# A change to a kernel

A Trainium2 kernel in raw Bass. Each change is traced through the code before it is run; then its result is given, and at the end why.

## The inputs

The reference program's inputs, by name, type and shape:

~~~text
x: float32 [6250, 64]
src: int32 [200000]
dst: int32 [200000]
edge_attr_64: float32 [200000, 64]
edge_weight1: float32 [200000, 1]
L0_gnn_Wa: float32 [64, 64]
L0_gnn_att_w: float32 [128, 1]
L0_gnn_Wg: float32 [64, 64]
L0_gnn_gate_w: float32 [192, 1]
L1_gnn_eng: float32 [64]
L1_gnn_enb: float32 [64]
L1_gnn_eW1: float32 [64, 256]
L1_gnn_eb1: float32 [256]
L1_gnn_eW2: float32 [256, 64]
L1_gnn_eb2: float32 [64]
L1_gnn_Wq: float32 [3, 64, 64]
L1_gnn_bq: float32 [3, 64]
L1_gnn_Wkn: float32 [3, 64, 64]
L1_gnn_bkn: float32 [3, 64]
L1_gnn_Wke: float32 [3, 64, 64]
L1_gnn_bke: float32 [3, 64]
L1_gnn_Wvn: float32 [3, 64, 64]
L1_gnn_bvn: float32 [3, 64]
L1_gnn_Wve: float32 [3, 64, 64]
L1_gnn_bve: float32 [3, 64]
L1_gnn_Wself: float32 [3, 64, 64]
L1_gnn_bself: float32 [3, 64]
L1_gnn_Wih: float32 [3, 64, 64]
L1_gnn_bih: float32 [3, 64]
L1_gnn_Whh: float32 [3, 64, 64]
L1_gnn_bhh: float32 [3, 64]
L1_gnn_Wout: float32 [3, 64, 64]
L1_gnn_bout: float32 [3, 64]
L1_gnn_n1g: float32 [3, 64]
L1_gnn_n1b: float32 [3, 64]
L1_gnn_n2g: float32 [3, 64]
L1_gnn_n2b: float32 [3, 64]
L1_gnn_mW1: float32 [3, 64, 256]
L1_gnn_mb1: float32 [3, 256]
L1_gnn_mW2: float32 [3, 256, 64]
L1_gnn_mb2: float32 [3, 64]
L1_gnn_ng: float32 [64]
L1_gnn_nb: float32 [64]
~~~

## The kernel

This version passes the check below. Parts that the changes do not touch are left out, as marked.

~~~python
import concourse.bass as bass
from concourse import mybir
from contextlib import ExitStack
P = 128
N = 6250
E = 200000
D = 64
H = 8
HD = D // H
L = 3
HID = 4 * D
C = 56
NCH = 28
T = C * NCH
EP = P * T
NT = 49
NPR = (NT + 1) // 2
NP = 2 * NPR * P
NW = NPR * P
TG = 7
NG = NT // TG
GN = TG * P
BLK = [(512 * k, min(512, NW - 512 * k)) for k in range(-(-NW // 512))]
NB = len(BLK)
PAIRS = C // 2
PT = C // 8
BIG = 1e30
# ... lines 28 to 31 left out
HX = H * (C + 1)
CX = C + 1
HV = HD + 1
W0 = 2 * D + 3
SCALE = float(HD) ** -0.5
NWIN = 17
BL = T // NT
NTW, NLW = 19, 30
A_DVE = 3 * NB
B_PE, B_ACT, B_DVE = 11, 8, 5
HALVES = (range(0, 3), range(3, NB))
PD_RP, PD_END = 6, 7
BSELF, BIH, BHH, BOUT, MB2, N1G, N1B, N2G, N2B, NGC, NBC = range(11)
def after(steps, step, k):
    half = HALVES[0] if k in HALVES[0] else HALVES[1]
    return steps * half.start + step * len(half) + k - half.start + 1
def build(nc, A, out):
    f32, bf16, i32 = mybir.dt.float32, mybir.dt.bfloat16, mybir.dt.int32
    ALU, ACT, AX = mybir.AluOpType, mybir.ActivationFunctionType, mybir.AxisListType
    IND = bass.IndirectOffsetOnAxis
    ctx = ExitStack()
    def dram(name, shape, dt=f32):
        return nc.dram_tensor(name, shape, dt, kind="Internal").ap()
# ... lines 55 to 62 left out
    xTd = dram("xTd", (P, NW))
# ... lines 64 to 66 left out
    def chunk_rows(t, width, c):
        return t[0:EP, :].rearrange("(p t) w -> p (t w)", p=P)[:, bass.ds(c * (C * width), C * width)]
    src_pt = A["src"].rearrange("(p t) -> p t", p=P)
    ew_pt = A["edge_weight1"].rearrange("(p t) o -> p (t o)", p=P)
    with ctx:
        def sbx(stack):
            return lambda name, shape, dt=f32: stack.enter_context(nc.sbuf_tensor(name, shape, dt))
        def sem(name):
            return ctx.enter_context(nc.semaphore(name))
        sb = sbx(ctx)
        ident = sb("ident", [P, P])
# ... lines 78 to 90 left out
        MX = sb("MX", [P, V1])
        MXT = sb("MXT", [V1, P])
        MT = sb("MT", [V1, P])
        VT = sb("VT", [V1, P])
# ... lines 95 to 97 left out
        FMT = sb("FMT", [D, 2, P])
# ... lines 99 to 101 left out
        Wkvp = sb("Wkvp", [P, 4 * D])
# ... lines 103 to 105 left out
        mW2s = sb("mW2s", [P, 2, 2, P])
        mb1c = sb("mb1c", [P, 2])
        bqkv = sb("bqkv", [P, 5, D])
        cb = sb("cb", [P, 12])
        bgc = sb("bgc", [P, 1])
        bkv = sb("bkv", [P, 2, D])
        PS = ctx.enter_context(nc.psum_tensor("PS", [P, 8, 512], f32))
# ... lines 113 to 124 left out
        waits_sp, waits_pool, waits_pe = sem("waits_sp"), sem("waits_pool"), sem("waits_pe")
# ... lines 126 to 136 left out
        ln_ready = sem("ln_ready")
# ... lines 138 to 149 left out
        l_t = sem("l_t")
        a_x, a_pe, a_dve, a_act, h_out = (sem(n) for n in ("a_x", "a_pe", "a_dve", "a_act", "h_out"))
# ... lines 152 to 160 left out
        kv_ready = sem("kv_ready")
# ... lines 162 to 168 left out
        b_x, b_pe, b_dve, b_act, b_out = (sem(n) for n in ("b_x", "b_pe", "b_dve", "b_act", "b_out"))
        c_x, c_pe, c_dve, c_act, c_out = (sem(n) for n in ("c_x", "c_pe", "c_dve", "c_act", "c_out"))
# ... lines 171 to 205 left out
        SY = S0[:, 0:R0 * CX].rearrange("p (r x) -> p r x", x=CX)
# ... lines 207 to 212 left out
        OHW = NT + P
# ... lines 214 to 219 left out
        blocks = S0f[:, 5000:5000 + T].bitcast(i32).rearrange("p (j b) -> p j b", b=BL)
# ... lines 221 to 223 left out
        def eview(n):
            at[0] += n
            return eaf[:, at[0] - n:at[0]]
# ... lines 227 to 270 left out
        QQ = sb("QQ", [P, C * D + D * CX])
        PX = sb("PX", [P, C * D])
        SX = sb("SX", [P, R1, CX])
        S1 = sb("S1", [P, C, R1])
        EA = sb("EA", [P, 2, PAIRS, P])
# ... lines 276 to 279 left out
        nX, nH, nB2, nB3 = (G1f[:, k * NW:(k + 1) * NW] for k in range(4))
# ... lines 281 to 284 left out
        PR = PX[:, 0:C * D].rearrange("p (c d) -> p c d", d=D)
# ... lines 286 to 289 left out
        nag = PRf[:, 0:2 * NPR * D]
        rows1 = Q1f[:, 0:NT * R1].rearrange("p (t w) -> p t w", t=NT)
        rden = Q1f[:, 4000:4000 + NT * H].rearrange("p (t h) -> p t h", t=NT)
        HIDDEN = (nH, nB2, nB3, nB4)
        nkv = [Q1f[:, 4608 + 1024 * k:4608 + 1024 * (k + 1)] for k in range(2)]
        def kv_of(b):
            return PS[:, b:b + 2, :].rearrange("p k (t w) -> p (k t) w", w=2 * D)
        def hold(eng, passed, s, value):
            eng.wait_ge(s, value)
            eng.sem_inc(passed, 1)
        block = ctx.enter_context(nc.Block())
        @block.sync
        def _(sp):
            def load_features(g):
                sp.dma_start(xg[:, :, :], A["x"][bass.ds(g * GN, GN), :].rearrange("(t p) d -> p t d", p=P)).then_inc(n0_x, 16)
# ... lines 305 to 319 left out
            def col(l, j, name, s):
                for q in range(2):
                    sp.dma_start(cb[q * D:(q + 1) * D, j:j + 1], A[name][bass.ds(l, 1), :].rearrange("o d -> d o"),
                                 allow_slow_non_contiguous=True).then_inc(s, 16)
            def mat(l, dst, name, s, rows=slice(0, D)):
                sp.dma_start(dst, A[name][bass.ds(l, 1), rows, :].rearrange("o a b -> (o a) b")).then_inc(s, 16)
            def edge_weights(l):
                for q in range(2):
                    rows = slice(q * D, (q + 1) * D)
                    for j, name in enumerate(("Wke", "Wve")):
                        mat(l, Wkvp[rows, (2 * q + j) * D:(2 * q + j + 1) * D], name, l_t)
            def table_weights(l):
                for j, name in ((N1G, "n1g"), (N1B, "n1b")):
                    col(l, j, name, l_t)
                for q in range(2):
                    rows = slice(q * D, (q + 1) * D)
                    for j, name in enumerate(("Wq", "Wkn", "Wvn")):
                        mat(l, Wqkv[rows, (3 * q + j) * D:(3 * q + j + 1) * D], name, l_t)
                for j, name in enumerate(("bq", "bkn", "bvn", "bke", "bve")):
                    sp.dma_start(bqkv[:, j, :], A[name][bass.ds(l, 1), :].broadcast_to([P, D])).then_inc(l_t, 16)
# ... lines 340 to 351 left out
            def store_tables(g):
                sp.wait_ge(n0_act, 4 * g + 4)
                sp.dma_start(tab0[bass.ds(g * GN, GN), :].rearrange("(t p) w -> p t w", p=P), tg[:, :, 0:W0]).then_inc(n0_tab, 16)
# ... lines 355 to 369 left out
            def loads(c, u, index):
                if index:
                    sp.wait_ge(seen0, c + 1)
                    sp.dma_start(srcI[:, u, :], src_pt[:, bass.ds(c * C, C)]).then_inc(idx0[u], 16)
                sp.wait_ge(xe_free, c + 1)
                sp.dma_start(xe[:, u, :, :].rearrange("p c d -> p (c d)"), chunk_rows(A["edge_attr_64"], D, c)).then_inc(xe_in[u], 16)
                sp.wait_ge(done0, c + 1)
                sp.dma_start(ewC[:, u, :], ew_pt[:, bass.ds(c * C, C)]).then_inc(in0[u], 16)
                sp.dma_start(s2C[:, u, :], chunk_rows(s2exp, 1, c)).then_inc(in0[u], 16)
                sp.dma_start(chunk_rows(qexp, D, c).rearrange("p (k n) -> p k n", k=8),
                             zeros[:, :].unsqueeze(1).broadcast_to([P, 8, C * D // 8])).then_inc(zq, 16)
# ... lines 381 to 385 left out
            def store_fixed(st, R, o):
                hold(sp, waits_sp, f_dve, o * 5 + 5)
                sp.dma_start(st[EP + 1:EP + 1 + P, :], wfix[:, 0:R]).then_inc(f_put, 16)
            store_fixed(st0, R0, 0)
# ... lines 390 to 395 left out
            sp.wait_ge(ea_out, 16 * (NCH + 1))
            sp.dma_start(nX, x1Td[:, :]).then_inc(a_x, 16)
            sp.wait_ge(a_x, 16)
            with sp.Fori(0, L) as l:
                for j, name in ((BSELF, "bself"), (BIH, "bih"), (BHH, "bhh"), (BOUT, "bout"), (MB2, "mb2"),
                                (N2G, "n2g"), (N2B, "n2b")):
                    col(l, j, name, l_w)
# ... lines 403 to 409 left out
                for kh in range(2):
                    sp.dma_start(mb1c[:, kh:kh + 1], A["mb1"][bass.ds(l, 1), kh * P:(kh + 1) * P].rearrange("o d -> d o"),
                                 allow_slow_non_contiguous=True).then_inc(l_w, 16)
                sp.dma_start(xTd[:, :], nX).then_inc(h_out, 16)
                for k in range(NB):
                    hold(sp, waits_sp, a_dve, l * A_DVE + 2 * NB + k + 1)
                    c0, w = BLK[k]
                    sp.dma_start(tabkv[2 * c0:2 * (c0 + w), :].rearrange("(t p) w -> p t w", p=P),
                                 nkv[k % 2][:, 0:2 * w].rearrange("p (t w) -> p t w", w=2 * D)).then_inc(a_out[k % 2], 16)
                sp.dma_start(hTd[:, :], nH).then_inc(h_out, 16)
                sp.dma_start(tabq[:, :].rearrange("(t p) d -> p t d", p=P), q_all[:, :, :]).then_inc(q_dram, 16)
                def sources(c, u):
                    sp.wait_ge(seen1, l * NCH + c + 1)
                    sp.dma_start(srcI[:, u, :], src_pt[:, bass.ds(c * C, C)]).then_inc(idx1[u], 16)
                def queries(c):
                    sp.wait_ge(q_flat, l * NCH + c + 1)
                    sp.dma_start(QQ[:, 0:C * D], chunk_rows(qexp, D, c)).then_inc(q_in, 16)
                def features(c, u):
                    sp.wait_ge(done1, l * NCH + c + 1)
                    sp.dma_start(EA[:, u, :, :].rearrange("p a b -> p (a b)"),
                                 eaT[bass.ds(c, 1), :, :].rearrange("o p n -> (o p) n")).then_inc(ea_in[u], 16)
                hold(sp, waits_sp, h_out, (l + 1) * 32)
                for k in range(2):
                    hold(sp, waits_sp, a_out[k], (l + 1) * (16 * ((NB + 1 - k) // 2)))
                for u in range(2):
                    sources(u, u)
                    features(u, u)
                table_weights(l + 1)
                hold(sp, waits_sp, q_put, (l + 1) * (16 * NT))
                hold(sp, waits_sp, q_first, (l + 1) * 16)
                sp.dma_start(qexp[0:EP, :].rearrange("(p t) d -> p t d", p=P)[:, 0, :], qb[:, :]).then_inc(q_done, 16)
                hold(sp, waits_sp, q_done, (l + 1) * 16)
                for u in range(2):
                    queries(u)
# ... lines 444 to 449 left out
                sp.dma_start(nH, hTd[:, :]).then_inc(b_x, 16)
                sp.dma_start(nX, xTd[:, :]).then_inc(b_x, 16)
                edge_weights(l + 1)
                hold(sp, waits_sp, b_dve, (l + 1) * (B_DVE * NB) + 1)
            for q in range(2):
                for j, name in ((NGC, "ng"), (NBC, "nb")):
                    sp.dma_start(cb[q * D:(q + 1) * D, j:j + 1], A[name].unsqueeze(1), allow_slow_non_contiguous=True).then_inc(c_x, 16)
            sp.dma_start(nH, x1Td[:, :]).then_inc(c_x, 16)
            for k in range(NB):
                sp.wait_ge(c_dve, 4 * NB + k + 1)
                c0, w = BLK[k]
                sp.dma_start(out[2 * c0:2 * (c0 + w), :].rearrange("(t p) d -> p t d", p=P),
                             nag[:, c0:c0 + w].rearrange("p (t d) -> p t d", d=D)).then_inc(c_out, 16)
            sp.wait_ge(c_out, 16 * NB)
        @block.gpsimd
        def _(pool):
# ... lines 466 to 472 left out
            for first, w in ((0, NT), (NT, P)):
                last = nc.gpsimd.iota(rep[:, first * NT:(first + w) * NT].rearrange("p (w c) -> p w c", c=NT),
                                      [[1, w], [0, NT]], base=0, channel_multiplier=0, **exact)
            last.then_inc(pool_c, 1)
            def gathers(u, G, tab, got, steps=range(C)):
                for t in steps:
                    nc.gpsimd.indirect_dma_start(out=G[:, u, t, :], out_offset=None, in_=tab[:, :],
                                                 in_offset=IND(ap=srcI[:, u, t:t + 1], axis=0)).then_inc(got(t), 16)
# ... lines 481 to 494 left out
            nc.gpsimd.indirect_dma_start(out=rfix[:, 0:W0], out_offset=None, in_=tab0[:, :],
                                         in_offset=IND(ap=firstI[:, 0:1], axis=0)).then_inc(s2_first, 16)
            pool.wait_ge(idx0[1], 16)
            gathers(1, G0, tab0, lambda t: got0[1])
            with pool.Fori(1, NCH // 2) as i:
                for u in range(2):
                    pool.wait_ge(idx0[u], 16 * i + 16)
                    hold(pool, waits_pool, done0, 2 * i + u + 1)
                    for k in range(PT):
                        if k > 0:
                            hold(pool, waits_pool, m_pe, 28 * (2 * i + u - 1) + (4 * k - 3 if k > 1 else 0))
                        gathers(u, G0, tab0, lambda t: got0[u], range(8 * k, 8 * k + 8))
            def fix_and_fetch(st, R, o, outs, rows):
                for out_, stored in outs:
                    hold(pool, waits_pool, out_, stored)
                nc.gpsimd.indirect_dma_start(out=rfix[:, 0:R], out_offset=None, in_=st[:, :],
                                             in_offset=IND(ap=fixI[:, 0:1], axis=0)).then_inc(f_got, 16)
                hold(pool, waits_pool, f_put, o * 16 + 16)
                for j in range(NT):
                    nc.gpsimd.indirect_dma_start(out=rows[:, j, :], out_offset=None, in_=st[:, :],
                                                 in_offset=IND(ap=endI[:, j:j + 1], axis=0)).then_inc(rows_got[j // 8], 16)
            fix_and_fetch(st0, R0, 0, [(st0_out, 16 * (NCH + 1) + 16), (st0_pad, 32)], rows0)
            pool.wait_ge(st1_pad, 32)
            with pool.Fori(0, L) as l:
                for j in range(NT):
                    if j % 8 == 0:
                        hold(pool, waits_pool, a_dve, l * A_DVE + 2 * NB + j // 8 + 1)
                    nc.gpsimd.indirect_dma_start(out=qexp[:, :], out_offset=IND(ap=startI[:, j:j + 1], axis=0),
                                                 in_=q_all[:, j, :], in_offset=None).then_inc(q_put, 16)
                hold(pool, waits_pool, q_dram, l * 16 + 16)
                nc.gpsimd.indirect_dma_start(out=qb[:, :], out_offset=None, in_=tabq[:, :],
                                             in_offset=IND(ap=firstI[:, 0:1], axis=0)).then_inc(q_first, 16)
                for k in range(2):
                    hold(pool, waits_pool, a_out[k], (l + 1) * (16 * ((NB + 1 - k) // 2)))
                hold(pool, waits_pool, h_out, (l + 1) * 32)
                with pool.Fori(0, NCH // 2) as i:
                    for u in range(2):
                        c = 2 * i + u
                        pool.wait_ge(idx1[u], l * (NCH // 2 * 16) + i * 16 + 16)
                        hold(pool, waits_pool, done1, l * NCH + c + 1)
                        gathers(u, G1, tabkv, lambda t: got1[u][t // 8], range(C // 2))
                        hold(pool, waits_pool, kv_ready, (l * NCH + c) * PT + 1)
                        gathers(u, G1, tabkv, lambda t: got1[u][t // 8], range(C // 2, C))
                fix_and_fetch(st1, R1, l + 1, [(st1_out, (l + 1) * (16 * (NCH + 1)) + 16)], rows1)
        @block.tensor
        def _(pe):
# ... lines 541 to 543 left out
            for t in range(NT):
                last = mm(PS[0:NT, 7, 0:P], ohc[:, t, 0:NT], ohc[:, t, NT:OHW], start=(t == 0), stop=(t == NT - 1))
            last.then_inc(k_pe, 1)
            pe.wait_ge(w_in, 16 * NWIN)
            pe.wait_ge(p_dve, 2)
# ... lines 549 to 578 left out
            def turn(u, s):
                for j in range(4):
                    t = 8 * s + 2 * j
                    last = tr(PS[:, 0, j * P:(j + 1) * P], xe[:, u, t:t + 2, :].rearrange("p a d -> p (a d)"), ident[:, :])
                last.then_inc(m_pe, 1)
            def fix(V, o, maxes, fm):
                pe.wait_ge(f_dve, o * 5 + 1)
                if fm is not None:
                    tr(PS[0:D, 2, 0:P], fm, ident[:, :])
                tr(PS[0:V, 0, 0:P], MX[:, 0:V], ident[:, :])
                tr(PS[0:V, 1, 0:P], maxes, ident[:, :]).then_inc(f_pe, 1)
                pe.wait_ge(f_dve, o * 5 + 3)
                if fm is not None:
                    tr(PS[:, 5, 0:D], FMT[:, 1, :], ident[0:D, 0:D])
                tr(PS[:, 3, 0:V], sh[0:V, 0, :], ident[0:V, 0:V])
                tr(PS[:, 4, 0:V], sh[0:V, 1, :], ident[0:V, 0:V]).then_inc(f_pe, 1)
            def edges(c, u, ahead):
                pe.wait_ge(xn_ready, c + 1)
                turn(u, 0)
                for s in range(PT):
# ... lines 599 to 605 left out
                    for r in range(2):
                        pe.wait_ge(m_act, 42 * c + 6 * s + 3 + 2 * r)
                        for kh in range(2):
                            last = mm(PS[:, 5, :], W2p[:, kh, r, :], hid8[:, r, kh, :],
                                      start=(r == 0 and kh == 0), stop=(r == 1 and kh == 1))
                    last.then_inc(m_pe, 1)
                    if not ahead and s == PT - 3:
                        pe.wait_ge(m_act, 42 * c + 6 * s + 7)
# ... lines 614 to 620 left out
            for k in range(NB):
                c0, w = BLK[k]
                pe.wait_ge(u_dve, NB + 2 + k)
                for j in range(w // P):
                    m = c0 // P + j
                    last = tr(PS[:, k, j * P:(j + 1) * P], xn0p[:, m * P:(m + 1) * P], ident[:, :])
                last.then_inc(u_pe, 1)
            def per_block(step, done, sem_, base, first):
                for k in range(NB):
                    hold(pe, waits_pe, sem_, base + first + k + 1)
                    step(k, *BLK[k]).then_inc(done, 1)
            def means(src):
                return lambda k, c0, w: mm(PS[:, k, 0:w], onesD[:, :], src[:, c0:c0 + w], start=True, stop=True)
            pe.wait_ge(a_x, 16)
            with pe.Fori(0, L) as l:
                hold(pe, waits_pe, l_t, (l + 1) * (16 * NTW))
                hold(pe, waits_pe, b_dve, l * (B_DVE * NB) + 1)
                for k in range(NB):
                    means(nX)(k, *BLK[k]).then_inc(a_pe, 1)
                per_block(means(nB3), a_pe, a_act, l * (2 * NB), 0)
                for k in range(NB):
                    c0, w = BLK[k]
                    hold(pe, waits_pe, a_dve, l * A_DVE + NB + k + 1)
                    if k == 0:
                        hold(pe, waits_pe, a_act, (l + 1) * (2 * NB))
                    if k >= 2:
                        hold(pe, waits_pe, a_dve, l * A_DVE + 2 * NB + k - 1)
                    for j in range(w // P):
                        last = mm(PS[:, 4 * (k % 2) + j, 0:6 * D], nH[:, c0 + j * P:c0 + (j + 1) * P], Wqkv[:, :], start=True, stop=True)
                    last.then_inc(a_pe, 1)
                with pe.Fori(0, NCH // 2) as i:
                    for u in range(2):
                        n = l * NCH + 2 * i + u
                        pe.wait_ge(ea_in[u], l * (NCH // 2 * 16) + i * 16 + 16)
                        for s in range(PT):
                            b = 2 * ((u * PT + s) % 3)
                            free = 2 if u == 0 and s < 2 else 1
                            pe.wait_ge(kv_used, n * PT + s + free)
                            for j in range(4):
                                last = mm(PS[:, b + j // 2, 2 * P * (j % 2):2 * P * (j % 2) + 2 * P], EA[:, u, 4 * s + j, :], Wkvp[:, :],
                                          start=True, stop=True)
                            last.then_inc(kv_ready, 1)
                fix(V1, l + 1, lastc[:, H:R1], None)
                hold(pe, waits_pe, l_w, (l + 1) * (16 * NLW))
                B = l * (B_DVE * NB) + 1
                def turned(k, c0, w):
                    for j in range(w // P):
                        last = tr(PS[:, k, j * P:(j + 1) * P], nag[:, c0 + j * P:c0 + (j + 1) * P], ident[:, :])
                    return last
                def gates(k, c0, w):
                    mm(PS[:, k, 0:w], Wn[:, 1, :], nB2[:, c0:c0 + w], start=True, stop=False)
                    return mm(PS[:, k, 0:w], Wn[:, 2, :], nH[:, c0:c0 + w], start=False, stop=True)
                def product(i, src):
                    return lambda k, c0, w: mm(PS[:, k, 0:w], Wn[:, i, :], src[:, c0:c0 + w], start=True, stop=True)
                def hidden(kh, q):
                    return lambda k, c0, w: mm(PS[:, k, 0:w], mW1s[:, q, kh * P:(kh + 1) * P], nB5[:, c0:c0 + w], start=True, stop=True)
                def folded(k, c0, w):
                    for n, src in enumerate(HIDDEN):
                        last = mm(PS[:, k, 0:w], mW2s[:, n // 2, n % 2, :], src[:, c0:c0 + w], start=(n == 0), stop=(n == 3))
                    return last
                A_ = l * (B_ACT * NB)
                def on(half, step, sem_, base, steps, awaited):
                    for k in half:
                        hold(pe, waits_pe, sem_, base + after(steps, awaited, k))
                        step(k, *BLK[k]).then_inc(b_pe, 1)
                for half in HALVES:
                    for k in half:
                        hold(pe, waits_pe, sums_ready, l * NB + k + 1)
                        turned(k, *BLK[k]).then_inc(b_pe, 1)
                    if half is HALVES[0]:
                        hold(pe, waits_pe, b_x, l * 32 + 32)
                    on(half, gates, b_act, A_, B_ACT, 0)
                    on(half, product(0, nH), b_act, A_, B_ACT, 1)
# ... lines 694 to 697 left out
                    for n in range(1, 4):
                        on(half, hidden(n // 2, n % 2), b_act, A_, B_ACT, 3 + n)
                    on(half, folded, b_act, A_, B_ACT, 7)
            pe.wait_ge(c_x, 80)
            for k in range(NB):
                means(nX)(k, *BLK[k]).then_inc(c_pe, 1)
            def tail(step, sem_, first):
                for k in range(NB):
                    pe.wait_ge(sem_, first + k + 1)
                    step(k, *BLK[k]).then_inc(c_pe, 1)
            def back(k, c0, w):
                for j in range(w // P):
                    last = tr(PS[:, k, j * P:(j + 1) * P], nB5[:, c0 + j * P:c0 + (j + 1) * P], ident[:, :])
                return last
# ... lines 712 to 716 left out
        def _(act):
# ... lines 718 to 729 left out
            def features(c, k):
                act.wait_ge(m_pe, 28 * c + k)
                f(xT8[:, :], PS[:, 0, :], ACT.Copy).then_inc(m_act, 1)
            def squares(c, u):
                act.wait_ge(cen_ready, c + 1)
                f(S0r[:, :, 0:D], xe[:, u, :, :], ACT.Square).then_inc(sq_ready, 1)
            def weights(c):
                act.wait_ge(d0_ready, c + 1)
                f(hold8f.rearrange("p (h x) -> p h x", x=CX), dd0[:, 0, :].unsqueeze(1).broadcast_to([P, 8, CX]), ACT.Exp)
                f(gain, dd0[:, 1, 1:CX], ACT.Exp).then_inc(e0_ready, 1)
            def roots(c):
                act.wait_ge(var_ready, c + 1)
                f(sd8[:, :], rs8[:, :], ACT.Sqrt, bias=epsc[:, 0:1], scale=1.0 / D).then_inc(sqrt_ready, 1)
            def fix_exp(V, o, scale):
                act.wait_ge(f_dve, o * 5 + 2)
                f(abE[0:V, :, :], ab[0:V, :, :], ACT.Exp, scale=scale).then_inc(f_act, 1)
                act.wait_ge(f_dve, o * 5 + 4)
                f(abE[:, :, 0:V], ab[:, :, 0:V], ACT.Exp, scale=scale).then_inc(f_act, 1)
            def last_states(c):
                half = [slice(0, C // 2), slice(C // 2, C)]
                act.wait_ge(st0_out, 16 * c + 16)
                act.wait_ge(done0, c + 3)
                f(S0r[:, half[0], :], SY[:, :, 1:1 + C // 2].rearrange("p r c -> p c r"), ACT.Copy).then_inc(s_half, 1)
                f(S0r[:, half[1], :], SY[:, :, 1 + C // 2:CX].rearrange("p r c -> p c r"), ACT.Copy).then_inc(s0_rows, 1)
                act.wait_ge(s_half, 1)
                act.dma_start(chunk_rows(st0, R0, c)[:, 0:C // 2 * R0], S0r[:, half[0], :].rearrange("p c w -> p (c w)")).then_inc(st0_out, 16)
                act.wait_ge(s0_rows, c + 2)
                act.dma_start(chunk_rows(st0, R0, c)[:, C // 2 * R0:C * R0], S0r[:, half[1], :].rearrange("p c w -> p (c w)")).then_inc(st0_out, 16)
# ... lines 758 to 803 left out
            for k in range(NB):
                c0, w = BLK[k]
                act.wait_ge(u_pe, k + 1)
                f(xT0[:, c0:c0 + w], PS[:, k, 0:w], ACT.Copy).then_inc(u_act, 1)
            def per_block(step, done, sem_, base, first):
                for k in range(NB):
                    act.wait_ge(sem_, base + first + k + 1)
                    step(k, *BLK[k]).then_inc(done, 1)
            def square(k, c0, w):
                return f(nB3[:, c0:c0 + w], nB5[:, c0:c0 + w], ACT.Square)
            def inverse_root(done, sem_, value, norm, blocks=range(NB)):
                for k in blocks:
                    c0, w = BLK[k]
                    act.wait_ge(sem_, value(k))
                    f(nB4[:, c0:c0 + w], PS[:, k, 0:w], ACT.Ln, bias=epsc[:, 0:1]).then_inc(ln_ready, 1)
                for k in blocks:
                    c0, w = BLK[k]
                    act.wait_ge(ln_ready, norm * NB + k + 1)
                    f(nB4[:, c0:c0 + w], nB4[:, c0:c0 + w], ACT.Exp, scale=-0.5).then_inc(done, 1)
            with act.Fori(0, L) as l:
                per_block(square, a_act, a_dve, l * A_DVE, 0)
                inverse_root(a_act, a_pe, lambda k: l * (3 * NB) + NB + k + 1, 2 * l)
                def query(n):
                    act.wait_ge(q_in, n * 16 + 16)
                    act.wait_ge(kv_used, n * PT + 3)
                    f(Qf[:, :, 1:CX], Q1.rearrange("p c d -> p d c"), ACT.Copy).then_inc(q_flat, 1)
# ... lines 830 to 859 left out
                P_ = l * (B_PE * NB)
                def on(half, step, sem_, base, steps, awaited):
                    for k in half:
                        act.wait_ge(sem_, base + after(steps, awaited, k))
                        step(k, *BLK[k]).then_inc(b_act, 1)
                for half in HALVES:
                    on(half, lambda k, c0, w: f(nB2[:, c0:c0 + w], PS[:, k, 0:w], ACT.Copy), b_pe, P_, B_PE, 0)
                    on(half, lambda k, c0, w: f(nB3[:, c0:c0 + w], PS[:, k, 0:w], ACT.Sigmoid, bias=bgc[:, 0:1]), b_pe, P_, B_PE, 1)
                    on(half, square, b_dve, l * (B_DVE * NB) + 1, B_DVE, 2)
                    inverse_root(b_act, b_pe, lambda k: P_ + after(B_PE, 5, k), 2 * l + 1, half)
                    for n in range(4):
                        on(half, lambda k, c0, w: f(HIDDEN[n][:, c0:c0 + w], PS[:, k, 0:w], ACT.Relu, bias=mb1c[:, n // 2:n // 2 + 1]),
                           b_pe, P_, B_PE, 6 + n)
            for n in range(2):
                per_block(square, c_act, c_dve, 0, 2 * n * NB)
                inverse_root(c_act, c_pe, lambda k: (2 * n + 1) * NB + k + 1, 2 * L + n)
        @block.vector
        def _(dve):
            v = nc.vector
# ... lines 879 to 881 left out
            def along(ap, shape):
                return ap.unsqueeze(len(shape) - 1).broadcast_to(shape)
# ... lines 884 to 1024 left out
            def centred(c, u, loaded):
                X = xe[:, u, :, :]
                dve.wait_ge(xe_in[u], loaded)
                red(mu8[:, :], X, AX.X, ALU.add)
                settle()
                ts(side, mu8[:, :], 1.0 / D, None, ALU.mult)
                settle()
                tt(X, X, along(side, [P, C, D]), ALU.subtract).then_inc(cen_ready, 1)
                settle()
            def scaled(c, u):
                X = xe[:, u, :, :]
                dve.wait_ge(sq_ready, c + 1)
                red(rs8[:, :], S0r[:, :, 0:D], AX.X, ALU.add).then_inc(var_ready, 1)
                dve.wait_ge(sqrt_ready, c + 1)
                v.reciprocal(side, sd8[:, :])
                settle()
                tt(X, X, along(side, [P, C, D]), ALU.mult).then_inc(xn_ready, 1)
                settle()
            def attend(c, u, i):
                G = G0[:, u, :, :]
# ... lines 1045 to 1099 left out
            def fix(V, o, state, spread, copied, fm):
                spread()
                settle().then_inc(f_dve, 1)
                dve.wait_ge(f_pe, o * 2 + 1)
                cp(MXT[0:V, :], PS[0:V, 0, 0:P])
                cp(VT[0:V, :], PS[0:V, 1, 0:P])
                if fm:
                    cp(FMT[:, 0, :], PS[0:D, 2, 0:P])
                settle()
                scan(MT[0:V, :], gmask[0:V, :], MXT[0:V, :], -BIG, ALU.add, ALU.max)
                if fm:
                    v.memset(FMT[:, 1, 0:1], -BIG)
                    settle()
                    scan(FMT[:, 1, 1:P], gmask[0:D, 0:P - 1], FMT[:, 0, 0:P - 1], -BIG, ALU.add, ALU.max)
                settle()
                tt(ab[0:V, 0, 1:P], MT[0:V, 0:P - 1], gmask[0:V, 1:P], ALU.add)
                v.memset(ab[0:V, 0, 0:1], -BIG)
                tt(ab[0:V, 1, :], MXT[0:V, :], MT[0:V, :], ALU.subtract)
                settle()
                tt(ab[0:V, 0, 1:P], ab[0:V, 0, 1:P], MT[0:V, 1:P], ALU.subtract).then_inc(f_dve, 1)
                dve.wait_ge(f_act, o * 2 + 1)
                tt(VT[0:V, :], VT[0:V, :], abE[0:V, 1, :], ALU.mult)
                v.memset(sh[0:V, 0, 0:1], -BIG)
                v.memset(sh[0:V, 1, 0:1], 0.0)
                cp(sh[0:V, 0, 1:P], MT[0:V, 0:P - 1])
                settle()
                scan(sh[0:V, 1, 1:P], abE[0:V, 0, 0:P - 1], VT[0:V, 0:P - 1], 0.0, ALU.mult, ALU.add)
                settle().then_inc(f_dve, 1)
                dve.wait_ge(f_pe, o * 2 + 2)
                dve.wait_ge(f_got, o * 16 + 16)
                copied()
                settle()
                tt(wide[:, 0, 0:V], MX[:, 0:V], PS[:, 3, 0:V], ALU.max)
                cp(wide[:, 1, 0:V], PS[:, 4, 0:V])
                settle()
                tt(ab[:, 0, 0:V], PS[:, 3, 0:V], wide[:, 0, 0:V], ALU.subtract)
                tt(ab[:, 1, 0:V], MX[:, 0:V], wide[:, 0, 0:V], ALU.subtract)
                settle().then_inc(f_dve, 1)
                dve.wait_ge(f_act, o * 2 + 2)
                return
            def join(V, first, maxes, R, fm):
                tt(wide[:, 1, 0:V], wide[:, 1, 0:V], abE[:, 0, 0:V], ALU.mult)
                tt(wfix[:, first:first + V], rfix[:, first:first + V], abE[:, 1, 0:V], ALU.mult)
                cp(wfix[:, 0:first], maxes)
                if fm:
                    tt(wfix[:, R - D:R], rfix[:, R - D:R], PS[:, 5, 0:D], ALU.max)
                settle()
                tt(wfix[:, first:first + V], wfix[:, first:first + V], wide[:, 1, 0:V], ALU.add)
                settle().then_inc(f_dve, 1)
            def spread0(row):
                cp(MX[:, 0:V0 - 1], row[:, 0:1].broadcast_to([P, V0 - 1]))
                v.memset(MX[:, V0 - 1:V0], 0.0)
# ... lines 1152 to 1207 left out
            dve.sem_inc(b_dve, 1)
            def per_block(step, done, sem_, base, first):
                for k in range(NB):
                    dve.wait_ge(sem_, base + first + k + 1)
                    step(k, *BLK[k]).then_inc(done, 1)
            def centre(src):
                return lambda k, c0, w: tt(nB5[:, c0:c0 + w], src[:, c0:c0 + w], PS[:, k, 0:w], ALU.subtract)
            def normed(dst, g_, b_):
                def step(k, c0, w):
                    out_ = tt(nB5[:, c0:c0 + w], nB5[:, c0:c0 + w], nB4[:, c0:c0 + w], ALU.mult)
                    if g_ is not None:
                        settle()
                        out_ = ts(dst[:, c0:c0 + w], nB5[:, c0:c0 + w], cb[:, g_:g_ + 1], cb[:, b_:b_ + 1], ALU.mult, ALU.add)
                    return out_
                return step
            dve.wait_ge(a_x, 16)
            with dve.Fori(0, L) as l:
                dve.wait_ge(l_t, (l + 1) * (16 * NTW))
                tt(bkv[:, :, :], bqkv[:, 1:3, :], bqkv[:, 3:5, :], ALU.add)
                per_block(centre(nX), a_dve, a_pe, l * (3 * NB), 0)
                for k in range(NB):
                    dve.wait_ge(a_act, l * (2 * NB) + NB + k + 1)
                    normed(nH, N1G, N1B)(k, *BLK[k])
                    settle().then_inc(a_dve, 1)
                for k in range(NB):
                    c0, w = BLK[k]
                    dve.wait_ge(a_pe, l * (3 * NB) + 2 * NB + k + 1)
                    if k >= 2:
                        dve.wait_ge(a_out[k % 2], l * (16 * ((NB + 1 - k % 2) // 2)) + 16 * (k // 2))
                    s_ = PS[:, 4 * (k % 2):4 * (k % 2) + w // P, 0:6 * D].rearrange("p j (q w) -> p j q w", q=2)
                    kv_ = nkv[k % 2][:, 0:2 * w].rearrange("p (j q w) -> p j q w", q=2, w=2 * D)
                    q_ = q_all[:, 2 * c0 // P:2 * (c0 + w) // P, :].rearrange("p (j q) d -> p j q d", q=2)
                    for q in range(2):
                        tt(kv_[:, :, q, :], s_[:, :, q, D:3 * D],
                           bkv[:, :, :].rearrange("p a d -> p (a d)").unsqueeze(1).broadcast_to([P, w // P, 2 * D]), ALU.add)
                        tt(q_[:, :, q, :], s_[:, :, q, 0:D], bqkv[:, 0, :].unsqueeze(1).broadcast_to([P, w // P, D]), ALU.add)
                    settle().then_inc(a_dve, 1)
                v.memset(gate8[:, :, 0:1], 0.0)
                with dve.Fori(0, NCH // 2) as i:
                    for u in range(2):
                        c = 2 * i + u
# ... lines 1249 to 1259 left out
                        for s in range(PT):
# ... lines 1261 to 1263 left out
                            if s == PT - 1:
                                dve.sem_inc(seen1, 1)
                            dve.wait_ge(kv_ready, n * PT + s + 2)
                            tt(kv_of(b)[:, :, 0:D], kv_of(b)[:, :, 0:D], G1[:, u, steps, 0:D], ALU.add)
                            tt(G1[:, u, steps, D:2 * D], kv_of(b)[:, :, D:2 * D], G1[:, u, steps, D:2 * D], ALU.add)
# ... lines 1269 to 1296 left out
                def spread1(row):
                    cp(MX[:, 0:V1].rearrange("p (j h) -> p j h", h=H), row[:, 0:H].unsqueeze(1).broadcast_to([P, HV, H]))
# ... lines 1299 to 1303 left out
                def sums(half):
                    for k in half:
                        c0, w = BLK[k]
                        t0, t1 = 2 * c0 // P, min(2 * (c0 + w) // P, NT)
                        dve.wait_ge(rows_got[k], (l + 2) * (16 * (t1 - t0)))
                        won = rows1[:, t0:t1, H:R1].rearrange("p t (j h) -> p t j h", h=H)
                        ts(rden[:, t0:t1, :], won[:, :, 0, :], 1e-16, None, ALU.add)
                        settle()
                        v.reciprocal(rden[:, t0:t1, :], rden[:, t0:t1, :])
                        settle()
                        tt(nag[:, t0 * D:t1 * D].rearrange("p (t h d) -> p t d h", h=H, d=HD),
                           won[:, :, 1:HV, :],
                           rden[:, t0:t1, :].unsqueeze(2).broadcast_to([P, t1 - t0, HD, H]), ALU.mult)
                        settle().then_inc(sums_ready, 1)
                def mix(k, c0, w):
                    stt(nB4[:, c0:c0 + w], PS[:, k, 0:w], cb[:, BSELF:BSELF + 1], nB2[:, c0:c0 + w], ALU.add, ALU.subtract)
                    settle()
                    tt(nB4[:, c0:c0 + w], nB4[:, c0:c0 + w], nB3[:, c0:c0 + w], ALU.mult)
                    settle()
                    return tt(nB4[:, c0:c0 + w], nB4[:, c0:c0 + w], nB2[:, c0:c0 + w], ALU.add)
                def onto_x(bias):
                    return lambda k, c0, w: stt(nX[:, c0:c0 + w], PS[:, k, 0:w], cb[:, bias:bias + 1], nX[:, c0:c0 + w], ALU.add, ALU.add)
                P_ = l * (B_PE * NB)
                def on(half, step, sem_, base, steps, awaited):
                    for k in half:
                        dve.wait_ge(sem_, base + after(steps, awaited, k))
                        step(k, *BLK[k]).then_inc(b_dve, 1)
                sums(HALVES[0])
                for half in HALVES:
# ... lines 1333 to 1336 left out
                    if half is HALVES[0]:
                        sums(HALVES[1])
                    on(half, onto_x(MB2), b_pe, P_, B_PE, 10)
                settle()
            per_block(centre(nX), c_dve, c_pe, 0, 0)
            for k in range(NB):
                c0, w = BLK[k]
                dve.wait_ge(c_act, NB + k + 1)
                normed(nB2, NGC, NBC)(k, c0, w)
                settle()
# ... lines 1347 to 1352 left out
_INS = {'x': 'x', 'src': 'src', 'dst': 'dst', 'edge_attr_64': 'edge_attr_64', 'edge_weight1': 'edge_weight1',
# ... lines 1354 to 1358 left out
_TABLE_WEIGHTS = ('n1g', 'n1b', 'Wq', 'Wkn', 'Wvn', 'Wke', 'Wve', 'bq', 'bkn', 'bvn', 'bke', 'bve')
def kernel(**inputs):
# ... lines 1361 to 1367 left out
    for short, name in _INS.items():
# ... lines 1369 to 1377 left out
        aps[short] = nc.dram_tensor(f"in_{short}", a.shape, _mybir.dt.from_np(a.dtype), kind="ExternalInput").ap()
    out = nc.dram_tensor("out_0", (NP, D), _mybir.dt.float32, kind="ExternalOutput").ap()
# ... lines 1380 to 1383 left out
~~~

## The check

Each version is built for the chip and then run in the instruction-level simulator with its race detector on. The run must end, and the outputs must be finite and agree with the reference within bounds. A version can fail by a data race, a semaphore race, a deadlock, NaN or inf, wrong values, a read of memory that it has not written, or a refusal by the build. The simulator fills memory that was never written with NaN and refuses most reads of bytes that still belong to an earlier tile.

## Change 1, to the kernel above

~~~diff
--- before.py
+++ after.py
@@ -38,6 +38,7 @@
 BL = T // NT
 NTW, NLW = 19, 30
 A_DVE = 3 * NB
+A_PE, A_ACT = 3 * NB, 2 * NB
 B_PE, B_ACT, B_DVE = 11, 8, 5
 HALVES = (range(0, 3), range(3, NB))
 PD_RP, PD_END = 6, 7
@@ -396,7 +397,7 @@
             sp.wait_ge(ea_out, 16 * (NCH + 1))
             sp.dma_start(nX, x1Td[:, :]).then_inc(a_x, 16)
             sp.wait_ge(a_x, 16)
-            with sp.Fori(0, L) as l:
+            def node_weights(l):
                 for j, name in ((BSELF, "bself"), (BIH, "bih"), (BHH, "bhh"), (BOUT, "bout"), (MB2, "mb2"),
                                 (N2G, "n2g"), (N2B, "n2b")):
                     col(l, j, name, l_w)
@@ -410,14 +411,21 @@
                 for kh in range(2):
                     sp.dma_start(mb1c[:, kh:kh + 1], A["mb1"][bass.ds(l, 1), kh * P:(kh + 1) * P].rearrange("o d -> d o"),
                                  allow_slow_non_contiguous=True).then_inc(l_w, 16)
-                sp.dma_start(xTd[:, :], nX).then_inc(h_out, 16)
-                for k in range(NB):
-                    hold(sp, waits_sp, a_dve, l * A_DVE + 2 * NB + k + 1)
+            def store_kv(l, half):
+                for k in half:
+                    hold(sp, waits_sp, a_dve, l * A_DVE + after(3, 2, k))
                     c0, w = BLK[k]
                     sp.dma_start(tabkv[2 * c0:2 * (c0 + w), :].rearrange("(t p) w -> p t w", p=P),
                                  nkv[k % 2][:, 0:2 * w].rearrange("p (t w) -> p t w", w=2 * D)).then_inc(a_out[k % 2], 16)
+            def store_rest():
                 sp.dma_start(hTd[:, :], nH).then_inc(h_out, 16)
                 sp.dma_start(tabq[:, :].rearrange("(t p) d -> p t d", p=P), q_all[:, :, :]).then_inc(q_dram, 16)
+            node_weights(0)
+            sp.dma_start(xTd[:, :], nX).then_inc(h_out, 16)
+            for half in HALVES:
+                store_kv(0, half)
+            store_rest()
+            def layer(l, last):
                 def sources(c, u):
                     sp.wait_ge(seen1, l * NCH + c + 1)
                     sp.dma_start(srcI[:, u, :], src_pt[:, bass.ds(c * C, C)]).then_inc(idx1[u], 16)
@@ -450,7 +458,17 @@
                 sp.dma_start(nH, hTd[:, :]).then_inc(b_x, 16)
                 sp.dma_start(nX, xTd[:, :]).then_inc(b_x, 16)
                 edge_weights(l + 1)
+                if not last:
+                    store_kv(l + 1, HALVES[0])
                 hold(sp, waits_sp, b_dve, (l + 1) * (B_DVE * NB) + 1)
+                if not last:
+                    node_weights(l + 1)
+                    sp.dma_start(xTd[:, :], nX).then_inc(h_out, 16)
+                    store_kv(l + 1, HALVES[1])
+                    store_rest()
+            with sp.Fori(0, L - 1) as l:
+                layer(l, False)
+            layer(L - 1, True)
             for q in range(2):
                 for j, name in ((NGC, "ng"), (NBC, "nb")):
                     sp.dma_start(cb[q * D:(q + 1) * D, j:j + 1], A[name].unsqueeze(1), allow_slow_non_contiguous=True).then_inc(c_x, 16)
@@ -518,7 +536,7 @@
             with pool.Fori(0, L) as l:
                 for j in range(NT):
                     if j % 8 == 0:
-                        hold(pool, waits_pool, a_dve, l * A_DVE + 2 * NB + j // 8 + 1)
+                        hold(pool, waits_pool, a_dve, l * A_DVE + after(3, 2, j // 8))
                     nc.gpsimd.indirect_dma_start(out=qexp[:, :], out_offset=IND(ap=startI[:, j:j + 1], axis=0),
                                                  in_=q_all[:, j, :], in_offset=None).then_inc(q_put, 16)
                 hold(pool, waits_pool, q_dram, l * 16 + 16)
@@ -631,23 +649,31 @@
                     step(k, *BLK[k]).then_inc(done, 1)
             def means(src):
                 return lambda k, c0, w: mm(PS[:, k, 0:w], onesD[:, :], src[:, c0:c0 + w], start=True, stop=True)
-            pe.wait_ge(a_x, 16)
-            with pe.Fori(0, L) as l:
+            def table(l, half, x_done):
                 hold(pe, waits_pe, l_t, (l + 1) * (16 * NTW))
-                hold(pe, waits_pe, b_dve, l * (B_DVE * NB) + 1)
-                for k in range(NB):
+                if half is HALVES[1]:
+                    hold(pe, waits_pe, a_dve, l * A_DVE + after(3, 2, half.start - 1))
+                for k in half:
+                    if x_done is not None:
+                        hold(pe, waits_pe, b_dve, x_done + after(B_DVE, 4, k))
                     means(nX)(k, *BLK[k]).then_inc(a_pe, 1)
-                per_block(means(nB3), a_pe, a_act, l * (2 * NB), 0)
-                for k in range(NB):
+                for k in half:
+                    hold(pe, waits_pe, a_act, l * A_ACT + after(2, 0, k))
+                    means(nB3)(k, *BLK[k]).then_inc(a_pe, 1)
+                for k in half:
                     c0, w = BLK[k]
-                    hold(pe, waits_pe, a_dve, l * A_DVE + NB + k + 1)
-                    if k == 0:
-                        hold(pe, waits_pe, a_act, (l + 1) * (2 * NB))
+                    hold(pe, waits_pe, a_dve, l * A_DVE + after(3, 1, k))
+                    if k == half.start:
+                        hold(pe, waits_pe, a_act, l * A_ACT + 2 * half.stop)
                     if k >= 2:
-                        hold(pe, waits_pe, a_dve, l * A_DVE + 2 * NB + k - 1)
+                        hold(pe, waits_pe, a_dve, l * A_DVE + after(3, 2, k - 2))
                     for j in range(w // P):
                         last = mm(PS[:, 4 * (k % 2) + j, 0:6 * D], nH[:, c0 + j * P:c0 + (j + 1) * P], Wqkv[:, :], start=True, stop=True)
                     last.then_inc(a_pe, 1)
+            pe.wait_ge(a_x, 16)
+            for half in HALVES:
+                table(0, half, None)
+            def layer(l, last):
                 with pe.Fori(0, NCH // 2) as i:
                     for u in range(2):
                         n = l * NCH + 2 * i + u
@@ -657,16 +683,16 @@
                             free = 2 if u == 0 and s < 2 else 1
                             pe.wait_ge(kv_used, n * PT + s + free)
                             for j in range(4):
-                                last = mm(PS[:, b + j // 2, 2 * P * (j % 2):2 * P * (j % 2) + 2 * P], EA[:, u, 4 * s + j, :], Wkvp[:, :],
-                                          start=True, stop=True)
-                            last.then_inc(kv_ready, 1)
+                                end = mm(PS[:, b + j // 2, 2 * P * (j % 2):2 * P * (j % 2) + 2 * P], EA[:, u, 4 * s + j, :], Wkvp[:, :],
+                                         start=True, stop=True)
+                            end.then_inc(kv_ready, 1)
                 fix(V1, l + 1, lastc[:, H:R1], None)
                 hold(pe, waits_pe, l_w, (l + 1) * (16 * NLW))
                 B = l * (B_DVE * NB) + 1
                 def turned(k, c0, w):
                     for j in range(w // P):
-                        last = tr(PS[:, k, j * P:(j + 1) * P], nag[:, c0 + j * P:c0 + (j + 1) * P], ident[:, :])
-                    return last
+                        end = tr(PS[:, k, j * P:(j + 1) * P], nag[:, c0 + j * P:c0 + (j + 1) * P], ident[:, :])
+                    return end
                 def gates(k, c0, w):
                     mm(PS[:, k, 0:w], Wn[:, 1, :], nB2[:, c0:c0 + w], start=True, stop=False)
                     return mm(PS[:, k, 0:w], Wn[:, 2, :], nH[:, c0:c0 + w], start=False, stop=True)
@@ -676,14 +702,16 @@
                     return lambda k, c0, w: mm(PS[:, k, 0:w], mW1s[:, q, kh * P:(kh + 1) * P], nB5[:, c0:c0 + w], start=True, stop=True)
                 def folded(k, c0, w):
                     for n, src in enumerate(HIDDEN):
-                        last = mm(PS[:, k, 0:w], mW2s[:, n // 2, n % 2, :], src[:, c0:c0 + w], start=(n == 0), stop=(n == 3))
-                    return last
+                        end = mm(PS[:, k, 0:w], mW2s[:, n // 2, n % 2, :], src[:, c0:c0 + w], start=(n == 0), stop=(n == 3))
+                    return end
                 A_ = l * (B_ACT * NB)
                 def on(half, step, sem_, base, steps, awaited):
                     for k in half:
                         hold(pe, waits_pe, sem_, base + after(steps, awaited, k))
                         step(k, *BLK[k]).then_inc(b_pe, 1)
                 for half in HALVES:
+                    if half is HALVES[1] and not last:
+                        hold(pe, waits_pe, a_dve, (l + 1) * A_DVE + after(3, 2, half.start - 1))
                     for k in half:
                         hold(pe, waits_pe, sums_ready, l * NB + k + 1)
                         turned(k, *BLK[k]).then_inc(b_pe, 1)
@@ -698,6 +726,11 @@
                     for n in range(1, 4):
                         on(half, hidden(n // 2, n % 2), b_act, A_, B_ACT, 3 + n)
                     on(half, folded, b_act, A_, B_ACT, 7)
+                    if not last:
+                        table(l + 1, half, B)
+            with pe.Fori(0, L - 1) as l:
+                layer(l, False)
+            layer(L - 1, True)
             pe.wait_ge(c_x, 80)
             for k in range(NB):
                 means(nX)(k, *BLK[k]).then_inc(c_pe, 1)
@@ -811,18 +844,23 @@
                     step(k, *BLK[k]).then_inc(done, 1)
             def square(k, c0, w):
                 return f(nB3[:, c0:c0 + w], nB5[:, c0:c0 + w], ACT.Square)
-            def inverse_root(done, sem_, value, norm, blocks=range(NB)):
+            def inverse_root(done, sem_, value, earlier, blocks=range(NB)):
                 for k in blocks:
                     c0, w = BLK[k]
                     act.wait_ge(sem_, value(k))
                     f(nB4[:, c0:c0 + w], PS[:, k, 0:w], ACT.Ln, bias=epsc[:, 0:1]).then_inc(ln_ready, 1)
                 for k in blocks:
                     c0, w = BLK[k]
-                    act.wait_ge(ln_ready, norm * NB + k + 1)
+                    act.wait_ge(ln_ready, earlier + k - blocks.start + 1)
                     f(nB4[:, c0:c0 + w], nB4[:, c0:c0 + w], ACT.Exp, scale=-0.5).then_inc(done, 1)
-            with act.Fori(0, L) as l:
-                per_block(square, a_act, a_dve, l * A_DVE, 0)
-                inverse_root(a_act, a_pe, lambda k: l * (3 * NB) + NB + k + 1, 2 * l)
+            def table(l, half, earlier):
+                for k in half:
+                    act.wait_ge(a_dve, l * A_DVE + after(3, 0, k))
+                    square(k, *BLK[k]).then_inc(a_act, 1)
+                inverse_root(a_act, a_pe, lambda k: l * A_PE + after(3, 1, k), earlier, half)
+            for half in HALVES:
+                table(0, half, half.start)
+            def layer(l, last):
                 def query(n):
                     act.wait_ge(q_in, n * 16 + 16)
                     act.wait_ge(kv_used, n * PT + 3)
@@ -866,13 +904,19 @@
                     on(half, lambda k, c0, w: f(nB2[:, c0:c0 + w], PS[:, k, 0:w], ACT.Copy), b_pe, P_, B_PE, 0)
                     on(half, lambda k, c0, w: f(nB3[:, c0:c0 + w], PS[:, k, 0:w], ACT.Sigmoid, bias=bgc[:, 0:1]), b_pe, P_, B_PE, 1)
                     on(half, square, b_dve, l * (B_DVE * NB) + 1, B_DVE, 2)
-                    inverse_root(b_act, b_pe, lambda k: P_ + after(B_PE, 5, k), 2 * l + 1, half)
+                    roots_done = l * (2 * NB) + NB + half.start * (1 if last else 2)
+                    inverse_root(b_act, b_pe, lambda k: P_ + after(B_PE, 5, k), roots_done, half)
                     for n in range(4):
                         on(half, lambda k, c0, w: f(HIDDEN[n][:, c0:c0 + w], PS[:, k, 0:w], ACT.Relu, bias=mb1c[:, n // 2:n // 2 + 1]),
                            b_pe, P_, B_PE, 6 + n)
+                    if not last:
+                        table(l + 1, half, roots_done + len(half))
+            with act.Fori(0, L - 1) as l:
+                layer(l, False)
+            layer(L - 1, True)
             for n in range(2):
                 per_block(square, c_act, c_dve, 0, 2 * n * NB)
-                inverse_root(c_act, c_pe, lambda k: (2 * n + 1) * NB + k + 1, 2 * L + n)
+                inverse_root(c_act, c_pe, lambda k: (2 * n + 1) * NB + k + 1, (2 * L + n) * NB)
         @block.vector
         def _(dve):
             v = nc.vector
@@ -1221,17 +1265,20 @@
                     return out_
                 return step
             dve.wait_ge(a_x, 16)
-            with dve.Fori(0, L) as l:
-                dve.wait_ge(l_t, (l + 1) * (16 * NTW))
-                tt(bkv[:, :, :], bqkv[:, 1:3, :], bqkv[:, 3:5, :], ALU.add)
-                per_block(centre(nX), a_dve, a_pe, l * (3 * NB), 0)
-                for k in range(NB):
-                    dve.wait_ge(a_act, l * (2 * NB) + NB + k + 1)
+            def table(l, half):
+                if half is HALVES[0]:
+                    dve.wait_ge(l_t, (l + 1) * (16 * NTW))
+                    tt(bkv[:, :, :], bqkv[:, 1:3, :], bqkv[:, 3:5, :], ALU.add)
+                for k in half:
+                    dve.wait_ge(a_pe, l * A_PE + after(3, 0, k))
+                    centre(nX)(k, *BLK[k]).then_inc(a_dve, 1)
+                for k in half:
+                    dve.wait_ge(a_act, l * A_ACT + after(2, 1, k))
                     normed(nH, N1G, N1B)(k, *BLK[k])
                     settle().then_inc(a_dve, 1)
-                for k in range(NB):
+                for k in half:
                     c0, w = BLK[k]
-                    dve.wait_ge(a_pe, l * (3 * NB) + 2 * NB + k + 1)
+                    dve.wait_ge(a_pe, l * A_PE + after(3, 2, k))
                     if k >= 2:
                         dve.wait_ge(a_out[k % 2], l * (16 * ((NB + 1 - k % 2) // 2)) + 16 * (k // 2))
                     s_ = PS[:, 4 * (k % 2):4 * (k % 2) + w // P, 0:6 * D].rearrange("p j (q w) -> p j q w", q=2)
@@ -1242,6 +1289,9 @@
                            bkv[:, :, :].rearrange("p a d -> p (a d)").unsqueeze(1).broadcast_to([P, w // P, 2 * D]), ALU.add)
                         tt(q_[:, :, q, :], s_[:, :, q, 0:D], bqkv[:, 0, :].unsqueeze(1).broadcast_to([P, w // P, D]), ALU.add)
                     settle().then_inc(a_dve, 1)
+            for half in HALVES:
+                table(0, half)
+            def layer(l, last):
                 v.memset(gate8[:, :, 0:1], 0.0)
                 with dve.Fori(0, NCH // 2) as i:
                     for u in range(2):
@@ -1337,7 +1387,12 @@
                     if half is HALVES[0]:
                         sums(HALVES[1])
                     on(half, onto_x(MB2), b_pe, P_, B_PE, 10)
-                settle()
+                    if not last:
+                        table(l + 1, half)
+                settle()
+            with dve.Fori(0, L - 1) as l:
+                layer(l, False)
+            layer(L - 1, True)
             per_block(centre(nX), c_dve, c_pe, 0, 0)
             for k in range(NB):
                 c0, w = BLK[k]
~~~

### Trace

1. Hunks in order.
- `A_PE, A_ACT = 21, 14` are added.
- SP: weight loads become `node_weights`, and the tabkv stores become `store_kv(l, half)`. Layer 0's table part is hoisted, each layer issues the next layer's part, and the last layer is peeled.
- Pool: the `a_dve` threshold becomes `after(3, 2, j // 8)`.
- PE: `table(l, half, x_done)` runs after each half of the node phase, on banks 0-7 of PS. Inner `last` becomes `end`, and a new `a_dve` hold precedes half 1.
- ACT: `table` is split by half, and `ln_ready` uses `earlier`.
- DVE: `table(l, half)` follows `onto_x(MB2)` of each half, touching nB5, nH, nkv, q_all and bkv. The final settle stays in `layer`.

2. Constants. NW = 25·128 = 3200, so NB = 7, halves are 0-2 and 3-6, and block 6 has width 128. DVE increments `a_dve` as centre 3, normed 3, evacuate 3, then 4, 4, 4. `after(3,2,k)` gives 7, 8, 9 for k = 0..2 and 18..21 for k = 3..6, as it should. `a_pe` has the same shape. `a_act` runs 3, 3, 4, 4: `after(2,1,2)` = 6, `after(2,1,6)` = 14, and `2 * half.stop` is 6 or 14. The counts agree.

3. `ln_ready`. Preamble: earlier 0 for half 0 and 3 for half 1, total 7. Layer 0: node half 0 starts at 7, table half 0 at 10, node half 1 at 0+7+6 = 13, table half 1 at 17, total 21. Layer 1 ends at 35. The last layer starts halves at 35 and 38 and ends at 42 = 2·L·NB, which the tail uses. No wait is short or unreachable.

4. PSUM, half 0 of table l+1. Do products on banks 0-7 hit a live bank? Means use banks 0-2, each after `b_dve, x_done + after(B_DVE, 4, k)`, so `onto_x` has read that bank. Product k=0 takes banks 0-3 after `a_act` 6: the Ln reads are done, and those follow the DVE centre reads. k=1 takes banks 4-7, where node half 1 has not begun; fix's reads of banks 3 and 4 precede `sums_ready`, which PE awaited. k=2 waits for `after(3,2,0)` = 7. Closed.

5. PSUM, later. Node half 1 writes banks 3-6 while products 1 and 2 could still be read. The new `hold(pe, waits_pe, a_dve, (l + 1) * A_DVE + after(3, 2, half.start - 1))` waits for 9, hence all three evacuations. In table half 1, k=3 goes to banks 4-7 after `a_act` 14 and evacuation of k=1; k=4 goes to banks 0-3 after evacuation of k=2. The first table has the same hold inside `table`. Products 5 and 6 meet the edge matmuls through `ea_in`, whose load SP issues after holding `a_dve` through block 6; DVE still finishes the table before entering that loop.

6. The removed settle between `onto_x` and centre. The Trainium skill's VectorE page says the DRAIN does not make a same-engine read-after-write safe. Does centre read nX stale? Centre k waits for `a_pe` means k, and PE issued that only after `b_dve` counted `onto_x` of k. The semaphore path replaces the settle. `bkv` is written before the normed settles and read after them.

7. Is `nH` normed too early? Half 0 columns of nH last served as HIDDEN[0], read by `folded`; `onto_x` waited for that and centre follows. Half 1's `gates` read other columns. The same chain covers nB3 to nB5 in square, Ln and Exp: all are column slices `c0:c0 + w`.

8. rows1, rden and nkv share Q1f. rden occupies 4000..4392 and nkv starts at 4608, so these are disjoint. rows1 starts at 0, and its extent needs R1, defined in left-out lines; in any case `sums(HALVES[1])` runs before table half 0 on the same DVE, after `rows_got`. q_all's placement is left out. Its block k spans the same 512 columns that nag's block k would, and its previous readers finished through `q_put` and `q_dram`→`q_first`, both held before the edge phase.

9. SP against DVE: deadlock? DVE at k=2 waits `a_out[0]` for the store of block 0; SP has issued edge_weights and sits in `store_kv(l + 1, HALVES[0])`, so it advances at 7. At k=5 DVE needs block 3's store, which SP issues after `b_dve, (l + 1) * 35 + 1`. All `onto_x` precede table half 1, so that value arrives. k=3 and k=4 need stores 1 and 2, already issued. At k=6, store 4 is issued at 19. No cycle.

10. Weights. `table_weights(l + 1)` and `edge_weights(l + 1)`, 15 + 4 = 19 loads, are issued before `store_kv`, so `l_t` reaches (l+2)·304. Overwriting Wqkv, bqkv and cb's N1 columns follows SP's holds to 21 for layer l. `node_weights(l + 1)` comes after every `onto_x`, so PE, ACT and DVE reads of those weights are over. tabkv is rewritten after DVE consumed all its gathers; hTd and xTd are rewritten after the `b_x` chain.

11. Pool can now scatter layer l+1 into qexp during node phase l. Its sources are blocks of q_all already counted in `a_dve`; qexp's readers ended with the edge phase, through `q_in`, ACT and DVE. q_dram and h_out totals stay 16 and 32 per layer.

12. A dropped wait: PE's `b_dve` ≥ 1 for layer 0. Could DVE still be reading PSUM? PE's printed last preamble work waits `u_dve, NB + 2 + k` and fills banks that ACT copies with `u_act`. nX reaches PE through `a_x`, after SP's `ea_out`. The x1Td store and some DVE lines are left out. The later a_pe consumers on DVE sit after its sem_inc, so nothing printed reads a bank that table(0) overwrites.

13. Python scope. `last` as a parameter would be clobbered by `last = mm`; the three printed sites became `end`, and `table` has its own local. `layer(L - 1, True)` skips every l+1 table; its weight prefetch at index 3 was also reached by the old loop. `HALVES` identity tests use the same objects.

14. The riskiest access is PE writing banks 3-6 for node half 1 after half 0's products; the new `a_dve` hold of 9 closes it, and the centre read of nX is closed by `b_dve`→`a_pe`. No printed line leaves a fault. The remaining doubt is the dropped layer-0 hold and left-out aliases. The forecast is a pass.

Verdict before the run: it passes the check (chance of passing: 83 in 100).

### Result

The version passed the check.

## Why change 1 passed

A near version failed with a data race:

~~~text
PsumBankConflict: PSUM bank conflict (core 0): DVE READ(PS) and the earlier PE WRITE(PS) both use PSUM bank 4, partitions 0-31, and nothing orders them: the earlier instruction is PE instruction #2561 and engine DVE is only synchronized with PE instructions through #2555.
Prior Instruction I-3307 :  PE Matmult out=[dt.float32@PS_set+2048:[[4096, 128], [1, 512]]] in=[dt.float32@G1_set+2048:[[14336, 128], [1, 512]], dt.float32@onesD_set:[[128, 128], [1, 128]]] start_tensor_calc=True stop_tensor_calc=True tile_size=(128, 128) tile_position=(0, 0)  update:S[a_pe]++1
[cut]
~~~

From that version to this one:

~~~diff
--- before.py
+++ after.py
@@ -652,4 +652,6 @@
             def table(l, half, x_done):
                 hold(pe, waits_pe, l_t, (l + 1) * (16 * NTW))
+                if half is HALVES[1]:
+                    hold(pe, waits_pe, a_dve, l * A_DVE + after(3, 2, half.start - 1))
                 for k in half:
                     if x_done is not None:
~~~

The weakest place is layer 0. There `table(0, HALVES[1], None)` directly follows `table(0, HALVES[0], None)`, and `x_done` None skips the `b_dve` hold.

Half 0's product k=1 fills banks 4-7, and k=2 fills banks 0-3; of the evacuations, k=2 waits only for k=0 (`a_dve` 7) and k=1 for none. Half 1's `means(nX)` then writes banks 3 to 6. The line `hold(pe, waits_pe, a_dve, l * A_DVE + after(3, 2, half.start - 1))` waits for `a_dve` 9, all three half-0 evacuations.

The near version lacks exactly those two lines. Its PE write is `PS_set+2048`, bank 4, from `G1_set+2048`, column 2048 of nX: `means` for k=4. The DVE read of bank 4 is likely evacuation k=1; the message does not print it. Bank 3 under evacuation k=2 is exposed the same way (not run).

Later layers also have the hold before `turned` and the `b_dve` holds. The earlier kernel issued every `means(nX)` before any product.

The rule, from the message and the Trainium skill's PSUM page: two engines must be ordered on one bank and quadrant.

On a chip. No chip run of this version is shown, and a pass in the simulator leaves that open.

The trace in hindsight. The forecast was right. Step 5 decided it: "The first table has the same hold inside `table`" is the line the near version lacks, though step 14 ranked the node half-1 hold above it.

Step 12 is false: "nothing printed reads a bank that table(0) overwrites". The printed ACT copy into `xT0` reads `PS[:, k, 0:w]`, banks 0 to 6, which `means(nX)` overwrites; for banks 0 to 2 its ordering would have to come through the partly unprinted lines behind PE's wait on `a_x`.

Step 12 leaned on left-out lines, and step 8 guessed the q_all and nag alias. The pass settles these for the simulator, including the dropped `b_dve` ≥ 1 hold.

To carry over. When a loop over PSUM blocks is split into halves, check the second half's first bank writes against the first half's last evacuations, especially in the hoisted first table, where other waits are skipped.
